# A change to a kernel

A Trainium2 kernel in raw Bass for eight cores. Each change is traced through the code before it is run; then its result is given, and at the end why.

## The inputs

From the reference program:

~~~python
kernel_name = 'mk_seq_postln_d1_jaxref_1024_f1c22a'
~~~

The reference program's inputs, by name, type and shape, before any split over the cores:

~~~text
L0_attn_src: float32 [2, 8192, 1024]
L0_attn_ln1_g: float32 [1024]
L0_attn_ln1_b: float32 [1024]
L0_attn_ln2_g: float32 [1024]
L0_attn_ln2_b: float32 [1024]
L0_attn_W1: float32 [1024, 4096]
L0_attn_b1: float32 [4096]
L0_attn_W2: float32 [4096, 1024]
L0_attn_b2: float32 [1024]
L0_ffn_Wg: float32 [8, 1024]
L0_ffn_bg: float32 [8]
L0_ffn_w1: float32 [8, 2048, 1024]
L0_ffn_w2: float32 [8, 1024, 1024]
~~~

## The kernel

This version passes the check below. Parts that the changes do not touch are left out, as marked.

~~~python
import numpy as np
import ml_dtypes
import concourse.bass as bass
import concourse.mybir as mybir
from concourse.bass_utils import run_bass_kernel_spmd
F32 = mybir.dt.float32
BF16 = mybir.dt.bfloat16
I32 = mybir.dt.int32
U32 = mybir.dt.uint32
AF = mybir.ActivationFunctionType
ALU = mybir.AluOpType
AX = mybir.AxisListType
NCORES = 8
T = 2048
HALO = 256
TH = T + 2 * HALO
D = 1024
DC = 8
H = 16
S = 8192
DFF = 4096
NHC = DFF // 128
NT = T // 128
NKT = TH // 128
NB = NT // 2
E = 8
MDFF = 2048
LN_EPS = 1e-5
CAP = 640
CT = CAP // 128
CH = CAP // 2
NSLOT = E * CAP
ROW = 1088
BIG = 4096.0
W_CT = 512
W_F = 520
W_S = 528
W_T = 536
PRE = (0, 1, 2, 4, 6)
NOS = 5
SBUF_BASE = 16512
SBUF_END = 229376 - 64
class Ctr:
    def __init__(self, nc, name):
        self.h = nc.alloc_semaphore(name)
        self.n = 0
    def inc(self, instr, k=1):
        instr.then_inc(self.h, k)
        self.n += k
        return (self.h, self.n)
    def now(self):
        return (self.h, self.n)
class Bump:
    def __init__(self, lo, hi):
        self.at, self.hi = lo, hi
    def take(self, nbytes):
        o = (self.at + 31) // 32 * 32
        self.at = o + nbytes
        assert self.at <= self.hi, (self.at, self.hi)
        return o
class Builder:
    def __init__(self):
        nc = self.nc = bass.Bass("TRN2", target_bir_lowering=False)
        assert nc.sbuf_base <= SBUF_BASE, nc.sbuf_base
        self.te, self.ve, self.se, self.sy, self.ge = nc.tensor, nc.vector, nc.scalar, nc.sync, nc.gpsimd
# ... lines 66 to 74 left out
        self.moe_entry()
    def wait(self, eng, *toks):
        for tok in toks:
            if tok is None:
                continue
            h, n = tok
            key = (eng.engine, id(h))
            if self.seen.get(key, 0) >= n:
                continue
            self.seen[key] = n
            eng.wait_ge(h, n)
    def dram(self):
        nc = self.nc
        def ext(name, shape, dt=F32):
            return nc.dram_tensor(name, shape, dt, kind="ExternalInput").ap()
        self.d_srcTB = ext("srcTB", [NKT, 128, DC, 128])
        self.d_srcP = ext("srcP", [TH, D])
        self.d_w1 = ext("w1", [D, DFF])
        self.d_w2 = ext("w2", [DFF, D])
# ... lines 94 to 104 left out
        self.d_out = nc.dram_tensor("out", [T, D], F32, kind="ExternalOutput").ap()
        self.d_y = nc.dram_tensor("y_d", [T, D], F32, kind="Internal").ap()
        self.d_acc = nc.dram_tensor("acc_d", [T, D], F32, kind="Internal").ap()
        self.d_pw1 = nc.dram_tensor("pw1_d", [len(PRE), 128, DC, MDFF], BF16, kind="Internal").ap()
        self.d_pw2 = nc.dram_tensor("pw2_d", [len(PRE), 128, DC, D], BF16, kind="Internal").ap()
        self.d_xg = nc.dram_tensor("xg_d", [NSLOT, ROW // 2], I32, kind="Internal").ap()
    def sbuf(self):
        nc = self.nc
        def at(name, shape, dt, off):
            return nc.alloc_sbuf_tensor_at(name, shape, dt, offset=off).ap()
        cb = Bump(SBUF_BASE, SBUF_BASE + 4352)
        def con(name, shape, dt):
            n = int(np.prod(shape[1:])) * (2 if dt == BF16 else 4)
            return at(name, shape, dt, cb.take(n))
        self.IDENT = con("ident_s", [128, 128], BF16)
# ... lines 120 to 127 left out
        self.VONES = con("vones_s", [128, NKT], BF16)
# ... lines 129 to 142 left out
        self.RD = [con(f"rd{k}_s", [128, 6], F32) for k in range(2)]
# ... lines 144 to 163 left out
        RO = W2O + 65536
        self.W1 = at("w1_s", [128, DC, DFF], BF16, W1O)
        self.W2 = at("w2_s", [128, NHC, D], BF16, W2O)
        nb = Bump(RO, SBUF_END)
# ... lines 168 to 173 left out
        RA = nb.at
        a = Bump(RA, SBUF_END)
        self.SRCB = at("srcb", [128, 7, DC, 128], BF16, a.take(7 * 2048))
        self.VTOK = at("vtok", [128, 7, H, 65], BF16, a.take(7 * 2080))
        self.SF = at("sf", [128, 6, D], F32, a.take(6 * 4096))
        x = Bump(W2O + 49152, W2O + 65536)
        self.ES = at("es", [128, 4, 1280], BF16, x.take(4 * 2560))
        self.TMP = at("tmpa", [128, 2, 384], F32, x.take(2 * 1536))
# ... lines 182 to 220 left out
        self.PS = nc.alloc_psum_tensor("ps", [128, 8, 512], F32).ap()
        self.PSB = self.PS.bitcast(BF16)
    def sems(self):
        nc = self.nc
        self.sT, self.sV, self.sS, self.sP = (Ctr(nc, "s_" + x) for x in "tvsp")
        self.cC = Ctr(nc, "c_const")
        self.cI = Ctr(nc, "c_ident")
        self.cKa, self.cKb = Ctr(nc, "c_ka"), Ctr(nc, "c_kb")
        self.cFa, self.cFb = Ctr(nc, "c_fa"), Ctr(nc, "c_fb")
        self.cB2 = Ctr(nc, "c_b2")
        self.cPW = [Ctr(nc, f"c_pw{k}") for k in range(len(PRE))]
        self.cSF = [Ctr(nc, f"c_sf{k}") for k in range(6)]
        self.cK = [Ctr(nc, f"c_k{k}") for k in range(7)]
        self.cYS = [Ctr(nc, f"c_ys{k}") for k in range(3)]
        self.cW1 = Ctr(nc, "c_w1")
        self.cW2 = Ctr(nc, "c_w2")
# ... lines 237 to 251 left out
    def preload_set(self, name):
        from concourse.hw_specs import get_activation_tables
        names = list(get_activation_tables(self.nc.m.arch).keys())
        self.se.add_instruction(mybir.InstLoadActFuncSet(
            name=self.nc.get_next_instruction_name(), act_func_set_id=names.index(name),
            ins=[], outs=[]))
    def stats(self, k, src):
        ve, sV = self.ve, self.sV
        ve.bn_stats(self.ST[k][:, 0:6], src[:, 0:512])
        self.wait(ve, sV.inc(ve.bn_stats(self.ST[k][:, 6:12], src[:, 512:1024])))
        self.wait(ve, sV.inc(ve.bn_aggr(self.MV[k], self.ST[k])))
        return sV.inc(ve.tensor_scalar_add(self.VE[k], self.MV[k][:, 1:2], LN_EPS))
    def rstd(self, k, v_ve):
        self.wait(self.ge, v_ve)
        return self.sP.inc(self.ge.tensor_tensor(self.RS[k], self.VE[k], self.MH, ALU.pow))
    def load_key(self, kt, *free):
        ge = self.ge
        self.wait(ge, *free)
        self.k_tok[kt] = self.cK[kt % 7].inc(ge.dma_start(out=self.SRCB[:, kt % 7], in_=self.d_srcTB[kt]), 16)
    def load_sf(self, kt, *free):
        sy = self.sy
        self.wait(sy, *free)
        self.sf_tok[kt] = self.cSF[kt % 6].inc(
            sy.dma_start(out=self.SF[:, (kt + 4) % 6], in_=self.d_srcP[128 * kt:128 * kt + 128, :]), 16)
    def build_v(self, kt, *free):
        ge, sl = self.ge, kt % 7
        self.wait(ge, *free)
        self.wait(ge, self.sf_tok[kt], self.v_const)
        ge.tensor_copy(self.VTOK[:, sl, :, 64:65], self.VONES[:, kt:kt + 1].unsqueeze(1).broadcast_to([128, H, 1]))
        self.vt_tok[kt] = self.sP.inc(ge.tensor_copy(
            self.VTOK[:, sl, :, 0:64], self.SF[:, (kt + 4) % 6].rearrange("p (h d) -> p h d", h=H)))
    def load_w(self, i):
        if i < 8:
            r = self.d_w1.rearrange("(c p) n -> p c n", p=128)
            self.w1_tok = self.cW1.inc(self.ge.dma_start(out=self.W1[:, i, :], in_=r[:, i, :]), 16)
        else:
            j = 4 * (i - 8)
            r = self.d_w2.rearrange("(c p) n -> p c n", p=128)
            self.w2_tok = self.cW2.inc(self.ge.dma_start(out=self.W2[:, j:j + 4, :], in_=r[:, j:j + 4, :]), 16)
    def prologue(self):
        te, ve, se, sy, ge = self.te, self.ve, self.se, self.sy, self.ge
        self.k_tok, self.sf_tok, self.vt_tok = {}, {}, {}
        for c, hp in ((self.cKa, 0), (self.cKb, 4)):
            tok = c.inc(ge.dma_start(out=self.SRCB[:, 0:5, hp:hp + 4, :],
                                     in_=self.d_srcTB[0:5, :, hp:hp + 4, :].rearrange("k p c n -> p k c n")), 16)
            if hp == 0:
                self.ka_tok = tok
        for kt in range(5):
            self.k_tok[kt] = self.cKb.now()
        v_ident = self.cI.inc(sy.dma_start(out=self.IDENT, in_=self.d_ident), 16)
        self.cC.inc(sy.dma_start(out=self.VONES, in_=self.d_vones), 16)
        self.v_const = self.cC.inc(sy.dma_start(out=self.TRI, in_=self.d_tri), 16)
        rows = self.d_srcP[0:640, :].rearrange("(k p) n -> p k n", p=128)
        for c, lo in ((self.cFa, 0), (self.cFb, 512)):
            c.inc(sy.dma_start(out=self.SF[:, 4:6, lo:lo + 512], in_=rows[:, 0:2, lo:lo + 512]), 16)
            c.inc(sy.dma_start(out=self.SF[:, 0:3, lo:lo + 512], in_=rows[:, 2:5, lo:lo + 512]), 16)
        for kt in range(5):
            self.sf_tok[kt] = self.cFb.now()
        self.load_sf(5)
        self.wait(ge, self.v_const)
        for kt in range(5):
            ge.tensor_copy(self.VTOK[:, kt, :, 64:65], self.VONES[:, kt:kt + 1].unsqueeze(1).broadcast_to([128, H, 1]))
        for half, c in ((0, self.cFa), (1, self.cFb)):
            self.wait(ge, c.now())
            for kt in range(5):
                tok = self.sP.inc(ge.tensor_copy(
                    self.VTOK[:, kt, 8 * half:8 * half + 8, 0:64],
                    self.SF[:, (kt + 4) % 6, 512 * half:512 * half + 512].rearrange("p (h d) -> p h d", h=8)))
                if half == 0:
                    self.va_tok = tok
                else:
                    self.vt_tok[kt] = tok
            if half == 0:
                self.load_key(5)
        self.load_key(6)
        for kt in (6, 7):
            self.load_sf(kt, self.vt_tok[kt - 6])
        ve.memset(self.ONESF, 1.0)
        ve.memset(self.ONESB, 1.0)
        ve.memset(self.MH, -0.5)
        ve.memzero(self.CZ)
        ve.memset(self.CO, 1.0)
        self.wait(ve, v_ident)
        v_id = self.sV.inc(ve.tensor_copy(self.IDENTF, self.IDENT))
        self.preload_set("exp_and_others")
        self.wait(te, self.ka_tok)
        t = self.sT.inc(te.matmul(self.PS[:, 0, :], self.SRCB[0:64, 2, 0, :], self.SRCB[0:64, 0:4, 0, :],
                                  start=True, stop=True))
        self.wait(ve, t)
        v = self.sV.inc(ve.tensor_reduce(self.MROW, self.PS[:, 0, :], AX.X, ALU.max))
        self.wait(te, v, v_id)
        t = self.sT.inc(te.matmul(self.PS[0:1, 1, 0:128], self.MROW, self.IDENTF, is_transpose=True,
                                  start=True, stop=True))
        self.wait(ve, t)
        v = self.sV.inc(ve.tensor_reduce(self.MROW[0:1, :], self.PS[0:1, 1, 0:128], AX.X, ALU.max))
        self.wait(te, v)
        t = self.sT.inc(te.matmul(self.PS[:, 1, 0:1], self.ONESF, self.MROW[0:1, :], start=True, stop=True))
        self.wait(ve, t)
        self.v_negm = self.sV.inc(ve.tensor_scalar(self.NEGM, self.PS[:, 1, 0:1], -1.0, 24.0, ALU.mult, ALU.add))
    def attention(self):
        te, ve, se, sy, ge = self.te, self.ve, self.se, self.sy, self.ge
        sT, sV, sS = self.sT, self.sV, self.sS
        PS, ES = self.PS, self.ES
        NU = NT * 8
        t_qk, t_pv, s_ex, v_mk, v_ev = {}, {}, {}, {}, {}
        self.wait(se, self.v_negm)
        self.wait(ve, self.v_const)
        self.wait(te, self.v_negm)
        tri = self.TRI.unsqueeze(1).broadcast_to([128, 2, 2, 128])
        def qk(n):
            i, hp = divmod(n, 8)
            b0 = 3 * (n % 2)
            if i > 0 or hp == 4:
                self.wait(te, *(self.k_tok[i + j] for j in range(5)))
            if n >= 2:
                self.wait(te, s_ex[n - 2])
            mm = t_e4 = None
            for j, hf in ((4, 0), (1, 1), (0, 0), (2, 1), (1, 0), (3, 1), (2, 0), (4, 1), (3, 0), (0, 1)):
                col = 896 * hf + 128 * j
                if (j, hf) == (0, 1):
                    self.wait(te, t_e4)
                mm = te.matmul(PS[:, b0 + col // 512, col % 512:col % 512 + 128],
                               self.SRCB[64 * hf:64 * hf + 64, (i + j) % 7, hp, :],
                               self.SRCB[64 * hf:64 * hf + 64, (i + 2) % 7, hp, :],
                               start=True, stop=True)
                if t_e4 is None:
                    t_e4 = sT.inc(mm)
            t_qk[n] = sT.inc(mm)
        def ex(n):
            b0 = 3 * (n % 2)
            self.wait(se, t_qk[n])
            if n >= 4:
                self.wait(se, t_pv[n - 4])
            src = bass.AP(PS.tensor, PS.offset + 512 * b0, [[4096, 128], [896, 2], [1, 640]])
            s_ex[n] = sS.inc(se.activation(ES[:, n % 4, :].rearrange("p (h k) -> p h k", h=2), src, AF.Exp,
                                           bias=self.NEGM))
        def mask(n):
            self.wait(ve, s_ex[n])
            e = bass.AP(ES.tensor, ES.offset + (n % 4) * 1280, [[5120, 128], [640, 2], [512, 2], [1, 128]])
            v_mk[n] = sV.inc(ve.tensor_mul(e, e, tri))
        def group(n):
            i, hp = divmod(n, 8)
            return 3 * i + hp // 3
        def pv(n):
            i, hp = divmod(n, 8)
            g = group(n)
            bank = 6 + g % 2
            if i == 0 and hp == 0:
                self.wait(te, self.va_tok)
            if i > 0 or hp == 4:
                self.wait(te, *(self.vt_tok[i + j] for j in range(5)))
            if hp % 3 == 0 and g >= 2:
                self.wait(te, v_ev[g - 2])
            self.wait(te, v_mk[n])
            mm = None
            for hf in range(2):
                c0 = 65 * (2 * (hp % 3) + hf)
                for j in range(5):
                    mm = te.matmul(PS[:, bank, c0:c0 + 65],
                                   ES[:, n % 4, 640 * hf + 128 * j:640 * hf + 128 * j + 128],
                                   self.VTOK[:, (i + j) % 7, 2 * hp + hf, :],
                                   start=(j == 0), stop=(j == 4))
            t_pv[n] = sT.inc(mm)
        def load_consts():
            for out, in_ in ((self.SUT, self.d_sut), (self.B1T, self.d_b1T), (self.MISC, self.d_misc),
                             (self.WG, self.d_wgT.rearrange("(c p) e -> p c e", p=128)),
                             (self.BG, self.d_bg.broadcast_to([128, E]))):
                self.c2_tok = self.cG1.inc(sy.dma_start(out=out, in_=in_), 16)
            self.cG1.inc(sy.dma_start(out=self.G1, in_=self.d_rows[0:1, :].broadcast_to([128, D])), 16)
            self.g1_tok = self.cG1.inc(sy.dma_start(out=self.B1, in_=self.d_rows[1:2, :].broadcast_to([128, D])), 16)
        def evict(n):
            i, hp = divmod(n, 8)
            if hp not in (2, 5, 7):
                return
            g = group(n)
            bank, k = 6 + g % 2, g % 2
            h0 = 6 * (hp // 3)
            nh = 6 if hp != 7 else 4
            p = PS[:, bank, 0:65 * nh].rearrange("p (h c) -> p h c", c=65)
            self.wait(ve, t_pv[n])
            self.wait(ve, sV.inc(ve.reciprocal(self.RD[k][:, 0:nh], p[:, :, 64])))
            tmp = self.TMP[:, k, 0:64 * nh].rearrange("p (h c) -> p h c", c=64)
            v_ev[g] = sV.inc(ve.tensor_mul(tmp, p[:, :, 0:64],
                                           self.RD[k][:, 0:nh].unsqueeze(2).broadcast_to([128, nh, 64])))
            self.wait(ve, v_ev[g], self.sf_tok[i + 2], self.vt_tok[i + 2])
            y = self.SF[:, i % 6, 64 * h0:64 * (h0 + nh)]
            v = sV.inc(ve.tensor_add(y, y, self.TMP[:, k, 0:64 * nh]))
            if hp == 7:
                self.wait(sy, v)
                self.ys_tok[i] = self.cYS[i % 3].inc(
                    sy.dma_start(out=self.d_y[128 * i:128 * i + 128, :], in_=self.SF[:, i % 6]), 16)
                if i == 0:
                    load_consts()
                if i >= 1 and i + 7 < NKT:
                    self.load_sf(i + 7, self.ys_tok[i - 1])
                if i in (3, 4):
                    self.load_u(i - 3)
# ... lines 449 to 451 left out
        for n in range(NU + 4):
            if n < NU:
                qk(n)
                ex(n)
            if 0 <= n - 1 < NU:
                mask(n - 1)
            if 0 <= n - 2 < NU:
                pv(n - 2)
            if 0 <= n - 4 < NU:
                evict(n - 4)
            if n % 8 == 3 and n < NU:
                i = n // 8
                if i + 5 < NKT:
                    self.build_v(i + 5, t_pv[8 * (i - 1) - 1] if i >= 2 else None)
                if i >= 1 and i + 6 < NKT:
                    self.load_key(i + 6, t_qk[8 * i - 1])
                if i < 12:
                    self.load_w(i)
                elif i >= 14:
# ... lines 471 to 481 left out
            if n == NU:
                self.wait(te, s_ex[NU - 2])
                for t in (0, 1):
                    self.prep_ut(t, self.vt_tok[NKT - 1], bank=2 - t)
        self.t_attn = t_pv[NU - 1]
        self.s_attn = s_ex[NU - 1]
        self.v_attn = sV.now()
    def load_u(self, t, *free):
        sy = self.sy
        self.wait(sy, self.ys_tok[t], *free)
        self.u_tok[t] = self.cU[t % 4].inc(sy.dma_start(out=self.U[t % 4], in_=self.d_y[128 * t:128 * t + 128, :]), 16)
    def load_sb(self, t, *free):
        sy = self.sy
        self.wait(sy, *free)
        self.sbl_tok[t] = self.cSB[t % 2].inc(
            sy.dma_start(out=self.SB[t % 2], in_=self.d_srcP[HALO + 128 * t:HALO + 128 * t + 128, :]), 16)
    def add_sb(self, t):
        ve = self.ve
        self.wait(ve, self.sbl_tok[t], self.g2_tok)
        self.v_sba[t] = self.sV.inc(ve.tensor_add(self.SB[t % 2], self.SB[t % 2], self.B2L))
    def prep_stats(self, t):
        self.wait(self.ve, self.u_tok[t])
        k = t % 2
        self.p_r1[t] = self.rstd(k, self.stats(k, self.U[t % 4]))
    def prep_affine(self, t):
        ve, se, ge, sV = self.ve, self.se, self.ge, self.sV
        k, u = t % 2, self.U[t % 4]
        self.wait(ve, self.g1_tok)
        self.wait(ve, sV.inc(ve.scalar_tensor_tensor(u, u, self.MV[k][:, 0:1], self.G1, ALU.subtract, ALU.mult)))
        self.wait(ve, self.p_r1[t])
        self.v_u[t] = sV.inc(ve.scalar_tensor_tensor(u, u, self.RS[k], self.B1, ALU.mult, ALU.add))
    def prep_cast(self, t):
        se = self.se
        self.wait(se, self.v_u[t], self.t_ut.get(t - 1), self.vt_tok[NKT - 1])
        self.s_ub[t] = self.sS.inc(se.copy(self.UBF1 if t == 1 else self.UBF, self.U[t % 4]))
    def transpose8(self, src, *toks, bank=3):
        te = self.te
        self.wait(te, *toks)
        if bank == 3:
            self.wait(te, self.x_bank3)
        mm = None
        for dc in range(DC):
            mm = te.matmul(self.PSB[:, bank, 128 * dc:128 * dc + 128], src[:, 128 * dc:128 * dc + 128], self.IDENT,
                           is_transpose=True, start=True, stop=True)
        return self.sT.inc(mm)
    def prep_ut(self, t, *free, bank=3):
        se = self.se
        self.t_ut[t] = self.transpose8(self.UBF1 if t == 1 else self.UBF, self.s_ub[t], bank=bank)
        self.wait(se, self.t_ut[t], *free)
        c = 128 * (t % 2)
        self.s_ut[t] = self.sS.inc(
            se.copy(self.UT[:, :, c:c + 128], self.PSB[:, bank, :].rearrange("p (c n) -> p c n", c=DC)))
        if bank == 3:
            self.x_bank3 = self.s_ut[t]
    def post(self, t):
        ve, se, sy, sV = self.ve, self.se, self.sy, self.sV
        k, u = 2 + t % 2, self.U[t % 4]
        b = 4 + 2 * (t % 2)
        self.wait(ve, self.t_f2[t], self.s_ub[t])
        self.v_f2[t] = sV.inc(ve.tensor_add(u, u, self.PS[:, b:b + 2, :].rearrange("p b n -> p (b n)")))
        self.wait(ve, self.v_f2[t])
        p = self.rstd(k, self.stats(k, u))
        self.wait(ve, sV.inc(ve.scalar_tensor_tensor(u, u, self.MV[k][:, 0:1], self.G2, ALU.subtract, ALU.mult)))
        self.wait(ve, p, self.v_sba[t])
        self.v_sb[t] = sV.inc(ve.scalar_tensor_tensor(u, u, self.RS[k], self.SB[t % 2], ALU.mult, ALU.add))
        self.wait(ve, self.v_sb[t])
        p = self.rstd(k, self.stats(k, u))
        self.wait(ve, p)
        self.v_x1[t] = sV.inc(ve.tensor_scalar(u, u, self.MV[k][:, 0:1], self.RS[k], ALU.subtract, ALU.mult))
        self.wait(sy, self.v_x1[t])
        self.ac_tok[t] = self.cAC[t % 4].inc(sy.dma_start(out=self.d_acc[128 * t:128 * t + 128, :], in_=u), 16)
        if t + 2 < NT:
            self.load_sb(t + 2, self.v_sb[t])
    def hi_cast(self, t):
        se = self.se
        self.wait(se, self.v_x1[t], self.sc_tok.get(t - 2), self.xi_tok if t % 2 else None)
        self.s_hi[t] = self.sS.inc(se.copy(self.HI[t % 2][:, 0:D], self.U[t % 4]))
    def low(self, t):
        ve = self.ve
        self.wait(ve, self.s_hi[t], self.t_lo.get(t - 1))
        self.v_lo[t] = self.sV.inc(ve.tensor_sub(self.LO, self.U[t % 4], self.HI[t % 2][:, 0:D]))
    def gate_hi(self, t):
        se = self.se
        tok = self.transpose8(self.HI[t % 2], self.s_hi[t])
        self.wait(se, tok, self.t_glo.get(t - 1))
        self.x_bank3 = self.s_ht[t] = self.sS.inc(
            se.copy(self.HT, self.PSB[:, 3, :].rearrange("p (c n) -> p c n", c=DC)))
    def gate_lo(self, t):
        te, se = self.te, self.se
        self.wait(te, self.s_ht[t], self.v_cum.get(t - 1))
        mm = None
        for dc in range(DC):
            mm = te.matmul(self.PS[:, 2, 0:16], self.HT[:, dc, :], self.WGC[:, dc, :], start=(dc == 0), stop=False)
        t_h = self.sT.inc(mm)
        self.t_lo[t] = tok = self.transpose8(self.LO, self.v_lo[t])
        self.wait(se, tok, t_h)
        self.x_bank3 = self.s_lt[t] = self.sS.inc(
            se.copy(self.HT, self.PSB[:, 3, :].rearrange("p (c n) -> p c n", c=DC)))
    def gate_mm(self, t):
        te, ve, se, sV = self.te, self.ve, self.se, self.sV
        g, PS = self.G, self.PS
        self.wait(te, self.s_lt[t])
        mm = None
        for dc in range(DC):
            mm = te.matmul(PS[:, 2, 0:8], self.HT[:, dc, :], self.WGC[:, dc, 0:8], start=False, stop=(dc == DC - 1))
        self.t_glo[t] = self.sT.inc(mm)
        w = lambda ins: self.wait(ve, sV.inc(ins))
        iota = self.MISC[:, 0:16].rearrange("p (a e) -> p a e", a=2)
        self.wait(ve, self.t_glo[t])
        w(ve.tensor_add(g["l1"], PS[:, 2, 8:16], self.BG))
        w(ve.tensor_add(g["lg"], PS[:, 2, 0:8], g["l1"]))
        w(ve.max(g["srt"], g["lg"]))
        sV.inc(ve.tensor_sub(g["df"], g["srt"][:, 1:2], g["srt"][:, 0:1]))
        v_df = sV.now()
        self.wait(se, v_df)
        s_ex = self.sS.inc(se.activation(g["ex"], g["df"], AF.Exp))
        w(ve.max_index(g["ix"], g["srt"], g["lg"]))
        w(ve.tensor_copy(g["ixf"], g["ix"][:, 0:2]))
        w(ve.tensor_tensor(g["oh"], iota, g["ixf"].unsqueeze(2).broadcast_to([128, 2, E]), ALU.is_equal))
        v_ind = sV.inc(ve.tensor_add(g["ind"], g["oh"][:, 0, :], g["oh"][:, 1, :]))
        sV.inc(ve.tensor_tensor(g["mm"][:, 0:1], g["ixf"][:, 0:1], g["ixf"][:, 1:2], ALU.min))
        w(ve.tensor_tensor(g["mm"][:, 1:2], g["ixf"][:, 0:1], g["ixf"][:, 1:2], ALU.max))
        w(ve.tensor_tensor(g["ohm"], iota, g["mm"].unsqueeze(2).broadcast_to([128, 2, E]), ALU.is_equal))
        hii = self.HII[t % 2]
        hif = hii.bitcast(F32)
        self.wait(ve, self.sc_tok.get(t - 2), self.xi_tok if t % 2 else self.v_hi0)
        sV.inc(ve.tensor_scalar(hii[:, W_F:W_F + 16].rearrange("p (a e) -> p a e", a=2), g["ohm"],
                                self.MISC[:, 32 + t:33 + t], BIG, ALU.mult, ALU.add))
        sV.inc(ve.tensor_scalar(hii[:, W_T:W_T + 1], self.MISC[:, 32 + t:33 + t], BIG, None, ALU.add))
        self.wait(ve, s_ex)
        w(ve.tensor_scalar_add(g["df"], g["ex"], 1.0))
        w(ve.reciprocal(g["w"][:, 0:1], g["df"]))
        w(ve.tensor_mul(g["w"][:, 1:2], g["ex"], g["w"][:, 0:1]))
        w(ve.tensor_mul(g["ow"], g["oh"], g["w"].unsqueeze(2).broadcast_to([128, 2, E])))
        w(ve.tensor_add(self.CTALL[:, t, :], g["ow"][:, 0, :], g["ow"][:, 1, :]))
        sV.inc(ve.tensor_copy(hif[:, W_CT:W_CT + 8], self.CTALL[:, t, :]))
        self.v_ind[t] = v_ind
    def gate_cnt(self, t):
        te, ve, ge, sV = self.te, self.ve, self.ge, self.sV
        g, PS = self.G, self.PS
# ... lines 622 to 628 left out
        w(ve.tensor_add(g["sl"], PS[:, 2, 16:24], self.BASEC))
        self.v_cum[t] = sV.inc(ve.tensor_add(self.BASEC, PS[:, 2, 24:32], self.BASEC))
        w(ve.tensor_mul(g["so"], g["oh"], g["sl"].unsqueeze(1).broadcast_to([128, 2, E])))
# ... lines 632 to 638 left out
    def ffn(self):
        te, ve, se, sy, ge = self.te, self.ve, self.se, self.sy, self.ge
        sT, sV, sS = self.sT, self.sV, self.sS
# ... lines 642 to 653 left out
        self.cB2.inc(sy.dma_start(out=self.B2F, in_=self.d_rows[4:5, :].broadcast_to([3, D])), 16)
# ... lines 655 to 668 left out
        lo = self.LO[0:3, :]
        self.wait(ve, self.cB2.now())
        for k in range(3):
            self.wait(ve, sV.inc(ve.tensor_copy(lo, self.B2F)))
# ... lines 673 to 680 left out
        def clear_lists():
            self.wait(se, v_in)
            self.xi_tok = self.cXI.inc(se.dma_start(
                out=self.d_xg.rearrange("(t p) c -> p t c", p=128),
                in_=self.HII[1].unsqueeze(1).broadcast_to([128, NSLOT // 128, ROW // 2])), 16)
# ... lines 686 to 688 left out
        precast = self.precast_list()
        s_h = {}
        for b in range(NB):
# ... lines 692 to 696 left out
            for hc in range(NHC):
# ... lines 698 to 707 left out
                s_h[n] = sS.inc(se.activation(self.HQ[:, hc, :], self.PS[:, bank, 0:256], AF.Relu,
                                              bias=self.B1T[:, hc:hc + 1]))
                self.t_f1end = t1
                if b == 0 and hc == 20:
                    clear_lists()
                if b > 0:
                    if hc == 0:
# ... lines 715 to 734 left out
                    if hc == 28:
                        self.add_sb(ta)
                        self.add_sb(tb)
                    if hc == 4 and precast:
                        precast.pop(0)()
                if more and hc == 15:
                    if b > 0:
                        self.load_u(na, self.ac_tok[pa], self.s_hi[pa], self.v_lo[pa])
                        self.load_u(nb, self.ac_tok[pb], self.s_hi[pb], self.v_lo[pb])
                if more and hc == 22:
                    self.prep_stats(na)
                    self.prep_affine(na)
                if more and hc == 26:
                    self.prep_stats(nb)
                    self.prep_affine(nb)
            self.wait(te, self.w2_tok, v_b2, self.v_attn)
            if not more:
                self.early_expert_loads()
            for k, t in enumerate((ta, tb)):
# ... lines 754 to 761 left out
                for hc in range(NHC):
# ... lines 763 to 770 left out
                    if more and k == 0:
                        if hc == 2:
                            self.prep_cast(na)
                        if hc == 8:
                            self.prep_ut(na, self.t_f1end)
                        if hc == 16:
                            self.prep_cast(nb)
                        if hc == 22:
                            self.prep_ut(nb)
                    if k == 1:
                        if hc == 4 and precast:
                            precast.pop(0)()
                        if hc == 22:
                            self.hi_cast(ta)
                            self.low(ta)
                        if not more and hc == 25:
                            self.gate_hi(ta)
                        if not more and hc == 28:
                            self.gate_lo(ta)
                self.t_f2[t] = sT.inc(mm)
        while precast:
            precast.pop(0)()
        ta, tb = NT - 2, NT - 1
        self.post(tb)
        self.gate_mm(ta)
# ... lines 796 to 803 left out
    def early_expert_loads(self):
        self.e1_tok, self.e2_tok = {}, {}
        self.load_w1e(0, self.t_f1end)
    def precast_list(self):
        ge = self.ge
        def part(x, w, lo, hi):
            def go():
                src, dst = ((self.d_mw1, self.d_pw1), (self.d_mw2, self.d_pw2))[w]
                self.pw_tok[x] = self.cPW[x].inc(ge.dma_start(
                    out=dst[x][:, lo:hi, :],
                    in_=src[PRE[x]].rearrange("(c p) n -> p c n", p=128)[:, lo:hi, :]), 16)
            return go
# ... lines 816 to 820 left out
    def moe_entry(self):
        nc = self.nc
        te, ve, se, sy, ge = self.te, self.ve, self.se, self.sy, self.ge
        sV = self.sV
        g = self.G
        self.preload_set("silu_and_others")
        self.wait(ve, sV.now())
        self.wait(ve, sV.inc(ve.tensor_sub(g["sl"], self.BASEC, self.MISC[:, 24:32])))
        self.wait(ve, sV.inc(ve.tensor_reduce(g["df"], g["sl"], AX.X, ALU.max)))
        v_fl = sV.inc(ve.tensor_scalar(self.FLAG, g["df"], float(CAP), None, ALU.is_gt))
        for eng in (te, ve, se, sy, ge):
            self.wait(eng, v_fl)
        over = nc.values_load(self.FLAG[0:1, 0:1], min_val=0, max_val=1, skip_runtime_bounds_check_because="written as 0 or 1 by is_gt")
        with nc.If(over > 0):
# ... lines 835 to 837 left out
        with nc.Else():
            self.sparse()
    def load_w1e(self, e, *free):
        if e in PRE:
            self.wait(self.sy, self.pw_tok[PRE.index(e)], *free)
            self.e1_tok[e] = self.cE1[e % 2].inc(
                self.sy.dma_start(out=self.W1E[e % 2], in_=self.d_pw1[PRE.index(e)]), 16)
            return []
        def part(c):
            def go():
                self.wait(self.ge, *free)
                self.e1_tok[e] = self.cD1[e % 2].inc(self.ge.dma_start(
                    out=self.W1E[e % 2][:, c:c + 2, :],
                    in_=self.d_mw1[e].rearrange("(c p) n -> p c n", p=128)[:, c:c + 2, :]), 16)
            return go
        return [part(c) for c in (0, 2, 4, 6)]
    def load_w2e(self, e, *free):
        if e in PRE:
            self.wait(self.sy, self.pw_tok[PRE.index(e)], *free)
            self.e2_tok[e] = self.cE2[e % 2].inc(
                self.sy.dma_start(out=self.W2E[e % 2], in_=self.d_pw2[PRE.index(e)]), 16)
            return
        self.wait(self.ge, *free)
        self.e2_tok[e] = self.cD2[e % 2].inc(self.ge.dma_start(
            out=self.W2E[e % 2], in_=self.d_mw2[e].rearrange("(c p) n -> p c n", p=128)), 16)
    def sparse(self):
        te, ve, se, sy, ge = self.te, self.ve, self.se, self.sy, self.ge
        sT, sV, sS, sP = self.sT, self.sV, self.sS, self.sP
        PS, PSB = self.PS, self.PSB
        xg_tok, ga_tok, gs_tok, os_tok = {}, {}, {}, {}
        t_xt, s_xt, t_w1, t_w2, v_y, v_o = {}, {}, {}, {}, {}, {}
        end_b = (self.t_f2end, self.v_cum[NT - 1], self.s_lt[NT - 1], self.sc_tok[NT - 1], self.sc_tok[NT - 2],
                 *(self.ac_tok[t] for t in range(NT - 4, NT)))
        def load_xg(e, *free):
            self.wait(sy, *free)
            xg_tok[e] = self.cXG[e % 2].inc(sy.dma_start(
                out=self.XGI[e % 2],
                in_=self.d_xg[CAP * e:CAP * e + CAP, :].rearrange("(t p) c -> p t c", p=128)), 16)
# ... lines 876 to 998 left out
                    def finish(gi=gi, sl=sl, q=q, p_r=p_r, k=k, t=t, e=e):
                        o = gi % NOS
                        self.wait(ve, p_r, os_tok.get(gi - NOS))
                        v_o[gi] = sV.inc(ve.tensor_scalar(self.OS[o], self.GA[sl], self.MV[q][:, 0:1], self.RS[q],
                                                          ALU.subtract, ALU.mult))
                        self.wait(ge, v_o[gi])
                        os_tok[gi] = self.cOS[o].inc(ge.indirect_dma_start(
                            out=self.d_out, out_offset=bass.IndirectOffsetOnAxis(ap=self.XGI[k][:, t, W_S + e:W_S + e + 1], axis=0),
                            in_=self.OS[o], in_offset=None, bounds_check=self.r_tok, oob_is_err=False), 16)
# ... lines 1008 to 1021 left out
        for c in self.cGS:
            self.wait(ge, c.now())
    def dense(self):
        nc = self.nc
        te, ve, se, sy, ge = self.te, self.ve, self.se, self.sy, self.ge
        fT, fV, fS, fP = (Ctr(nc, "f_" + x) for x in "tvsp")
        fD, fO = Ctr(nc, "f_d"), Ctr(nc, "f_o")
        PS, PSB = self.PS, self.PSB
# ... lines 1030 to 1032 left out
        for eng in (te, ve, se, sy, ge):
            self.wait(eng, *end_b)
        self.wait(ge, *self.e1_tok.values(), *self.e2_tok.values())
        W1E, W2E = self.W1E[0], self.W2E[0]
        o_tok = t_end = v_end = None
        for c in range(4):
            rows = self.d_acc[512 * c:512 * c + 512, :].rearrange("(t p) n -> p t n", p=128)
            self.wait(ge, t_end, v_end, o_tok)
            fD.inc(ge.dma_start(out=self.FX, in_=rows), 16)
            self.wait(ge, fD.now())
            d_x = fD.inc(ge.dma_start(out=self.FY, in_=rows), 16)
            self.wait(te, d_x)
            for t in range(4):
                if t:
                    self.wait(te, fS.now())
                mm = None
                for dc in range(DC):
# ... lines 1050 to 1052 left out
                fS.inc(se.copy(self.FXT[:, :, 128 * t:128 * t + 128],
                               PSB[:, 0, :].rearrange("p (c n) -> p c n", c=DC)))
            self.wait(te, fS.now())
            for e in range(E):
                self.wait(ge, t_end, v_end, d_x)
                fD.inc(ge.dma_start(out=W1E, in_=self.d_mw1[e].rearrange("(c p) n -> p c n", p=128)), 16)
                self.wait(ge, fD.now())
                d_w = fD.inc(ge.dma_start(out=W2E, in_=self.d_mw2[e].rearrange("(c p) n -> p c n", p=128)), 16)
                self.wait(te, d_w, v_end)
                for j in range(DC):
                    if j:
                        self.wait(te, fV.now())
                    mm = None
                    for x in range(2):
# ... lines 1067 to 1071 left out
                    if j:
                        self.wait(se, fV.now())
                    s = fS.inc(se.activation(self.FSG, PS[:, 0, :], AF.Silu))
                    self.wait(ve, s, tt)
                    fV.inc(ve.tensor_mul(self.FA[:, j, :], self.FSG, PS[:, 1, :]))
                self.wait(te, fV.now())
                for t in range(4):
                    if t:
                        self.wait(te, fV.now())
                    mm = None
                    for hf in range(2):
# ... lines 1083 to 1104 left out
_NC_CACHE = {}
def get_nc():
    if "nc" not in _NC_CACHE:
        _NC_CACHE["nc"] = Builder().nc
    return _NC_CACHE["nc"]
def make_inputs(core, X):
    bf = ml_dtypes.bfloat16
    b, t0 = core // 4, 2048 * (core % 4)
    src = np.asarray(X["L0_attn_src"][b], np.float32)
    pad = np.zeros((TH, D), np.float32)
    lo, hi = max(0, t0 - HALO), min(S, t0 + T + HALO)
    pad[lo - (t0 - HALO):hi - (t0 - HALO)] = src[lo:hi]
    srcTB = np.ascontiguousarray(pad.reshape(NKT, 128, DC, 128).transpose(0, 3, 2, 1))
    inside = (np.arange(TH) + t0 - HALO >= 0) & (np.arange(TH) + t0 - HALO < S)
    vones = inside.reshape(NKT, 128).T.astype(np.float32).astype(bf)
    k = np.arange(128)[:, None]
# ... lines 1121 to 1123 left out
    misc[:, 0:16] = np.tile(np.arange(8), 2)[None, :]
    misc[0:3, 16:19] = np.eye(3)
    misc[:, 24:32] = (np.arange(8) * CAP)[None, :]
    misc[:, 32:48] = np.arange(16)[None, :] * 128 + np.arange(128)[:, None] - BIG
    f = lambda n: np.asarray(X[n], np.float32)
    return {
        "srcTB": srcTB,
        "srcP": pad,
        "w1": np.ascontiguousarray(f("L0_attn_W1")),
        "w2": np.ascontiguousarray(f("L0_attn_W2")),
# ... lines 1134 to 1146 left out
def kernel(**inputs):
    nc = get_nc()
    in_maps = [make_inputs(c, inputs) for c in range(NCORES)]
    res = run_bass_kernel_spmd(nc, in_maps, core_ids=list(range(NCORES)))
    out = np.empty((2, S, D), np.float32)
    for c in range(NCORES):
        b, t0 = c // 4, 2048 * (c % 4)
        out[b, t0:t0 + T] = np.asarray(res.results[c]["out"])
    return out
~~~

## The check

Each version is built for the chip and then run in the instruction-level simulator with its race detector on. The run must end, and the outputs must be finite and agree with the reference within bounds. A version can fail by a data race, a semaphore race, a deadlock, NaN or inf, wrong values, a read of memory that it has not written, or a refusal by the build. The simulator fills memory that was never written with NaN and refuses most reads of bytes that still belong to an earlier tile.

## Change 1, to the kernel above

~~~diff
--- before.py
+++ after.py
@@ -36,7 +36,7 @@
 W_F = 520
 W_S = 528
 W_T = 536
-PRE = (0, 1, 2, 4, 6)
+PRE = (0, 1, 3, 5)
 NOS = 5
 SBUF_BASE = 16512
 SBUF_END = 229376 - 64
@@ -87,7 +87,6 @@
         nc = self.nc
         def ext(name, shape, dt=F32):
             return nc.dram_tensor(name, shape, dt, kind="ExternalInput").ap()
-        self.d_srcTB = ext("srcTB", [NKT, 128, DC, 128])
         self.d_srcP = ext("srcP", [TH, D])
         self.d_w1 = ext("w1", [D, DFF])
         self.d_w2 = ext("w2", [DFF, D])
@@ -225,12 +224,10 @@
         self.sT, self.sV, self.sS, self.sP = (Ctr(nc, "s_" + x) for x in "tvsp")
         self.cC = Ctr(nc, "c_const")
         self.cI = Ctr(nc, "c_ident")
-        self.cKa, self.cKb = Ctr(nc, "c_ka"), Ctr(nc, "c_kb")
         self.cFa, self.cFb = Ctr(nc, "c_fa"), Ctr(nc, "c_fb")
         self.cB2 = Ctr(nc, "c_b2")
         self.cPW = [Ctr(nc, f"c_pw{k}") for k in range(len(PRE))]
         self.cSF = [Ctr(nc, f"c_sf{k}") for k in range(6)]
-        self.cK = [Ctr(nc, f"c_k{k}") for k in range(7)]
         self.cYS = [Ctr(nc, f"c_ys{k}") for k in range(3)]
         self.cW1 = Ctr(nc, "c_w1")
         self.cW2 = Ctr(nc, "c_w2")
@@ -264,10 +261,18 @@
     def rstd(self, k, v_ve):
         self.wait(self.ge, v_ve)
         return self.sP.inc(self.ge.tensor_tensor(self.RS[k], self.VE[k], self.MH, ALU.pow))
-    def load_key(self, kt, *free):
-        ge = self.ge
-        self.wait(ge, *free)
-        self.k_tok[kt] = self.cK[kt % 7].inc(ge.dma_start(out=self.SRCB[:, kt % 7], in_=self.d_srcTB[kt]), 16)
+    def key_blocks(self, kt, hp, n, bank, col):
+        mm = None
+        for j in range(n):
+            mm = self.te.matmul(self.PSB[:, bank, col + 128 * j:col + 128 * j + 128],
+                                self.VTOK[:, kt % 7, 2 * (hp + j):2 * (hp + j) + 2, 0:64], self.IDENT,
+                                is_transpose=True, start=True, stop=True)
+        return self.sT.inc(mm)
+    def key_copy(self, eng, ctr, kt, hp, n, bank, col, *toks):
+        self.wait(eng, *toks)
+        dst = self.SRCB[:, kt % 7, hp:hp + n, :]
+        src = self.PSB[:, bank, col:col + 128 * n].rearrange("p (c k) -> p c k", c=n)
+        return ctr.inc(eng.tensor_copy(dst, src) if eng is self.ve else eng.copy(dst, src))
     def load_sf(self, kt, *free):
         sy = self.sy
         self.wait(sy, *free)
@@ -291,13 +296,6 @@
     def prologue(self):
         te, ve, se, sy, ge = self.te, self.ve, self.se, self.sy, self.ge
         self.k_tok, self.sf_tok, self.vt_tok = {}, {}, {}
-        for c, hp in ((self.cKa, 0), (self.cKb, 4)):
-            tok = c.inc(ge.dma_start(out=self.SRCB[:, 0:5, hp:hp + 4, :],
-                                     in_=self.d_srcTB[0:5, :, hp:hp + 4, :].rearrange("k p c n -> p k c n")), 16)
-            if hp == 0:
-                self.ka_tok = tok
-        for kt in range(5):
-            self.k_tok[kt] = self.cKb.now()
         v_ident = self.cI.inc(sy.dma_start(out=self.IDENT, in_=self.d_ident), 16)
         self.cC.inc(sy.dma_start(out=self.VONES, in_=self.d_vones), 16)
         self.v_const = self.cC.inc(sy.dma_start(out=self.TRI, in_=self.d_tri), 16)
@@ -317,13 +315,10 @@
                 tok = self.sP.inc(ge.tensor_copy(
                     self.VTOK[:, kt, 8 * half:8 * half + 8, 0:64],
                     self.SF[:, (kt + 4) % 6, 512 * half:512 * half + 512].rearrange("p (h d) -> p h d", h=8)))
-                if half == 0:
-                    self.va_tok = tok
-                else:
+                if half:
                     self.vt_tok[kt] = tok
             if half == 0:
-                self.load_key(5)
-        self.load_key(6)
+                self.va_tok = tok
         for kt in (6, 7):
             self.load_sf(kt, self.vt_tok[kt - 6])
         ve.memset(self.ONESF, 1.0)
@@ -334,7 +329,11 @@
         self.wait(ve, v_ident)
         v_id = self.sV.inc(ve.tensor_copy(self.IDENTF, self.IDENT))
         self.preload_set("exp_and_others")
-        self.wait(te, self.ka_tok)
+        self.wait(te, self.va_tok, v_ident)
+        t_k = [self.key_blocks(kt, 0, 4, kt, 0) for kt in range(5)]
+        self.k_half = [self.key_copy(*((ve, self.sV) if kt % 2 else (se, self.sS)), kt, 0, 4, kt, 0, t_k[kt])
+                       for kt in range(5)]
+        self.wait(te, *self.k_half)
         t = self.sT.inc(te.matmul(self.PS[:, 0, :], self.SRCB[0:64, 2, 0, :], self.SRCB[0:64, 0:4, 0, :],
                                   start=True, stop=True))
         self.wait(ve, t)
@@ -353,7 +352,7 @@
         sT, sV, sS = self.sT, self.sV, self.sS
         PS, ES = self.PS, self.ES
         NU = NT * 8
-        t_qk, t_pv, s_ex, v_mk, v_ev = {}, {}, {}, {}, {}
+        t_qk, t_pv, s_ex, v_mk, v_ev, t_kb, v_kc = {}, {}, {}, {}, {}, {}, {}
         self.wait(se, self.v_negm)
         self.wait(ve, self.v_const)
         self.wait(te, self.v_negm)
@@ -364,7 +363,11 @@
             if i > 0 or hp == 4:
                 self.wait(te, *(self.k_tok[i + j] for j in range(5)))
             if n >= 2:
-                self.wait(te, s_ex[n - 2])
+                self.wait(te, s_ex[n - 2], v_kc.get(n - 2))
+            kt = i + 5
+            if kt < NKT and 3 <= hp < 7:
+                self.wait(te, self.vt_tok[kt])
+                t_kb[n] = self.key_blocks(kt, 2 * (hp - 3), 2, b0 + 1, 256)
             mm = t_e4 = None
             for j, hf in ((4, 0), (1, 1), (0, 0), (2, 1), (1, 0), (3, 1), (2, 0), (4, 1), (3, 0), (0, 1)):
                 col = 896 * hf + 128 * j
@@ -385,6 +388,20 @@
             src = bass.AP(PS.tensor, PS.offset + 512 * b0, [[4096, 128], [896, 2], [1, 640]])
             s_ex[n] = sS.inc(se.activation(ES[:, n % 4, :].rearrange("p (h k) -> p h k", h=2), src, AF.Exp,
                                            bias=self.NEGM))
+        def second_halves():
+            free = None
+            self.wait(te, self.vt_tok[4])
+            for kt in range(5):
+                eng, ctr = (ve, sV) if kt % 2 else (se, sS)
+                if kt >= 2:
+                    self.wait(te, self.k_tok[kt - 2])
+                t = self.key_blocks(kt, 4, 4, 7, 512 * (kt % 2))
+                self.k_tok[kt] = self.key_copy(eng, ctr, kt, 4, 4, 7, 512 * (kt % 2), t)
+        def key_part(n):
+            if n in t_kb:
+                i, hp = divmod(n, 8)
+                v_kc[n] = self.key_copy(ve, sV, i + 5, 2 * (hp - 3), 2, 3 * (n % 2) + 1, 256, t_kb[n], s_ex[n])
+                self.k_tok[i + 5] = v_kc[n]
         def mask(n):
             self.wait(ve, s_ex[n])
             e = bass.AP(ES.tensor, ES.offset + (n % 4) * 1280, [[5120, 128], [640, 2], [512, 2], [1, 128]])
@@ -402,6 +419,8 @@
                 self.wait(te, *(self.vt_tok[i + j] for j in range(5)))
             if hp % 3 == 0 and g >= 2:
                 self.wait(te, v_ev[g - 2])
+            if g == 1:
+                self.wait(te, self.k_tok[3], self.k_tok[4])
             self.wait(te, v_mk[n])
             mm = None
             for hf in range(2):
@@ -453,18 +472,20 @@
             if n < NU:
                 qk(n)
                 ex(n)
+            if n == 1:
+                second_halves()
             if 0 <= n - 1 < NU:
+                key_part(n - 1)
                 mask(n - 1)
             if 0 <= n - 2 < NU:
                 pv(n - 2)
             if 0 <= n - 4 < NU:
                 evict(n - 4)
+            if n % 8 == 0 and n < NU and n // 8 + 5 < NKT:
+                i = n // 8
+                self.build_v(i + 5, t_pv[8 * (i - 1) - 1] if i >= 2 else None)
             if n % 8 == 3 and n < NU:
                 i = n // 8
-                if i + 5 < NKT:
-                    self.build_v(i + 5, t_pv[8 * (i - 1) - 1] if i >= 2 else None)
-                if i >= 1 and i + 6 < NKT:
-                    self.load_key(i + 6, t_qk[8 * i - 1])
                 if i < 12:
                     self.load_w(i)
                 elif i >= 14:
@@ -708,7 +729,7 @@
                 s_h[n] = sS.inc(se.activation(self.HQ[:, hc, :], self.PS[:, bank, 0:256], AF.Relu,
                                               bias=self.B1T[:, hc:hc + 1]))
                 self.t_f1end = t1
-                if b == 0 and hc == 20:
+                if b == 0 and hc == 8:
                     clear_lists()
                 if b > 0:
                     if hc == 0:
@@ -735,18 +756,16 @@
                     if hc == 28:
                         self.add_sb(ta)
                         self.add_sb(tb)
-                    if hc == 4 and precast:
-                        precast.pop(0)()
-                if more and hc == 15:
-                    if b > 0:
+                    if hc == 26:
+                        for go in precast[2 * b - 2:2 * b]:
+                            go()
+                    if more and hc == 2:
                         self.load_u(na, self.ac_tok[pa], self.s_hi[pa], self.v_lo[pa])
+                    if more and hc == 15:
                         self.load_u(nb, self.ac_tok[pb], self.s_hi[pb], self.v_lo[pb])
                 if more and hc == 22:
                     self.prep_stats(na)
                     self.prep_affine(na)
-                if more and hc == 26:
-                    self.prep_stats(nb)
-                    self.prep_affine(nb)
             self.wait(te, self.w2_tok, v_b2, self.v_attn)
             if not more:
                 self.early_expert_loads()
@@ -773,13 +792,13 @@
                             self.prep_cast(na)
                         if hc == 8:
                             self.prep_ut(na, self.t_f1end)
-                        if hc == 16:
+                            self.prep_stats(nb)
+                            self.prep_affine(nb)
+                        if hc == 20:
                             self.prep_cast(nb)
-                        if hc == 22:
+                        if hc == 27:
                             self.prep_ut(nb)
                     if k == 1:
-                        if hc == 4 and precast:
-                            precast.pop(0)()
                         if hc == 22:
                             self.hi_cast(ta)
                             self.low(ta)
@@ -788,8 +807,6 @@
                         if not more and hc == 28:
                             self.gate_lo(ta)
                 self.t_f2[t] = sT.inc(mm)
-        while precast:
-            precast.pop(0)()
         ta, tb = NT - 2, NT - 1
         self.post(tb)
         self.gate_mm(ta)
@@ -1114,7 +1131,6 @@
     pad = np.zeros((TH, D), np.float32)
     lo, hi = max(0, t0 - HALO), min(S, t0 + T + HALO)
     pad[lo - (t0 - HALO):hi - (t0 - HALO)] = src[lo:hi]
-    srcTB = np.ascontiguousarray(pad.reshape(NKT, 128, DC, 128).transpose(0, 3, 2, 1))
     inside = (np.arange(TH) + t0 - HALO >= 0) & (np.arange(TH) + t0 - HALO < S)
     vones = inside.reshape(NKT, 128).T.astype(np.float32).astype(bf)
     k = np.arange(128)[:, None]
@@ -1127,7 +1143,6 @@
     misc[:, 32:48] = np.arange(16)[None, :] * 128 + np.arange(128)[:, None] - BIG
     f = lambda n: np.asarray(X[n], np.float32)
     return {
-        "srcTB": srcTB,
         "srcP": pad,
         "w1": np.ascontiguousarray(f("L0_attn_W1")),
         "w2": np.ascontiguousarray(f("L0_attn_W2")),
~~~

### Trace

1. Hunks in order.
- `PRE` goes from 5 experts to 4, which resizes `d_pw1`, `d_pw2` and `cPW`.
- `srcTB` is dropped as input, in `dram` and in `make_inputs`. Semaphores `cKa`, `cKb` and `cK` go.
- `load_key` is replaced by `key_blocks` (TensorE transposes of VTOK into PSB) and `key_copy` (VectorE or ScalarE, PSB to SRCB).
- Prologue: first key halves for kt 0..4 use banks 0..4.
- Attention: `qk` adds transposes in bank b0+1. `second_halves` uses bank 7. `key_part` copies, `pv` adds a wait at g == 1, and `build_v` moves from n%8 == 3 to n%8 == 0.
- FFN: `clear_lists` moves to hc 8. Precasts are issued in pairs, and `load_u`, `prep_stats`, `prep_affine`, `prep_cast` and `prep_ut` are moved.

2. PRE. The printed loads use `e in PRE` and `PRE.index(e)`, and the DRAM shapes follow `len(PRE)`. The precast slices `precast[2*b-2:2*b]` for b = 1..7 cover 14 items. The list length and the remaining expert scheduling are in omitted lines of `precast_list` and `sparse`, so whether 14 covers everything is left undecided.

3. Do the transposes give the old SRCB contents? `srcTB` was [kt, d, c, token]. `VTOK[:, kt%7, 2c:2c+2, 0:64]` is 128 tokens by 128 features of chunk c, cast to bf16 by GpSimd. Its transpose is [feature, token], and `key_copy` puts it at `SRCB[:, kt%7, c, :]`. The layout agrees. The output is bf16, unit step and 128 long, so the pairing rule of PE transposes is met. The VONES column 64 is excluded by 0:64.

4. Prologue. TensorE waits for `va_tok`, the last half-0 cast of kt 4, and for `v_ident`. Heads 0..7 are written, which is what chunks 0..3 need. Each kt has its own bank, kt 0..4 in 0..4, with 512 bf16 elements = 1024 bytes. ScalarE copies kt 0, 2, 4 and VectorE copies 1, 3, each in a bank nobody else touches then. `self.wait(te, *self.k_half)` precedes the MROW matmul into bank 0 and the later ones into bank 1. The old `ka_tok` wait is thereby replaced. The ScalarE copies follow the preload, and copy is in every table set.

5. `qk` with its key transposes. At n = 3: i = 0, kt = 5, b0 = 3, so bank 4, bf16 columns 256..511, i.e. fp32 128..255. The scores use flat columns 0..639 and 896..1535, which in the middle bank are 0..127 and 384..511. No bytes are shared, and `ex` reads only the score ranges. A later `start=True` clears bits, not data, so the transposed blocks survive. The transposes use all 128 rows, while the following (4,0) score matmul uses rows 0..63 of that same range, so the two overlap in the array and MATMULs start and complete in program order. The (0,1) matmul waits on `t_e4`, issued after them.

6. `key_part(3)` runs at loop n = 4. Its VectorE copy waits for `t_kb[3]` and `s_ex[3]`, so ScalarE has left bank 4. `qk(5)` waits for `s_ex[3]` and `v_kc[3]` before writing banks 3..5 again. SRCB slot 5 is first read by tile 1: `qk(8)` waits for `k_tok[5]`, set to `v_kc[6]` by then. Middle trip i = 7: kt 12 goes to slot 5, last used by tile 5's window 5..9, whose scores finished before. Last: i = 14 gives kt 19, and i = 15 makes none.

7. `build_v` at n = 8i. For i = 2 it waits for `t_pv[7]`, traced at n = 9. `sf_tok` 5, 6, 7 come from the prologue. For i = 3, `sf_tok[8]` comes from evicting tile 1 at n = 19, before 24. Then `qk(8i+3)` finds `vt_tok[i+5]`. GpSimd depends on older TensorE work only, so no cycle appears.

8. `second_halves`, at n = 1 after `ex(1)`. TensorE waits for `vt_tok[4]`, then the loop runs:
- kt 0: four transposes into bank 7, bf16 0..511, token t0. ScalarE waits t0 and copies that half.
- kt 1: `if kt >= 2` is false, so TensorE has no wait. Four transposes go into bank 7, bf16 512..1023, token t1. VectorE waits t1 and copies.
- kt 2: TensorE waits only for `k_tok[0]`, then writes bank 7, lower half.
- kt 3 waits `k_tok[1]`, upper half. kt 4 waits `k_tok[2]`, lower half.

9. Does anything order the kt 0 ScalarE read of bank 7 against the kt 1 TensorE write of bank 7? The read starts once t0 fires. The kt 1 transposes follow t0's instruction directly on TensorE, with no semaphore between. Both cover all four quadrants. The halves are disjoint bytes, yet the Trainium skill's PSUM page says two engines in one bank and quadrant collide whichever columns they touch, and that the guard must be by bank. A column split protects nothing.

10. The same holds further on. The kt 2 write waits for ScalarE's `k_tok[0]` but not for VectorE's copy of kt 1 (`k_tok[1]`) in the same bank. ScalarE's copy of kt 0 and VectorE's of kt 1 may also read together, since VectorE waits only t1. Token `k_tok[kt-2]` always covers the same half, never the other one. Step 4 used a bank per kt, and step 6 held VectorE behind `s_ex[n]`; here no such separation exists. The `g == 1` wait on `k_tok[3]` and `k_tok[4]` concerns only the later PV use of bank 7.

11. FFN moves. `prep_stats(nb)` and `prep_affine(nb)` now precede `prep_cast(nb)` at hc 20, with `prep_ut(nb)` at 27; `prep_cast(nb)` waits `t_ut[na]`, set at hc 8. `load_u(na)` at hc 2 needs `ac_tok[pa]`, whose position lies in omitted lines, so it cannot be settled. `clear_lists` waits for `v_in`, whose producer is also not shown.

12. Weighing. Layout, slot reuse and the per-tile key path close. What stands is bank 7 in `second_halves`: TensorE writes one half while ScalarE or VectorE reads the other, with no wait either way, early in attention and independent of data. The forecast is a PSUM bank conflict reported by the race detector. The remaining doubt is whether the detector counts disjoint columns of a bank, plus the unseen FFN lines.

Verdict before the run: it fails with a data race (chance of passing: 17 in 100).

### Result

The version was refused by the build.

~~~text
AssertionError: matmul: the stationary operand (lhsT) lowers to [[7280, 128], [65, 2], [1, 64]], which must be a [K, M] pattern with exactly one free dimension (got 3 dims including the partition dim); slice or rearrange lhsT so its free dims merge (the compiler back end: "RHS AP can only have one free dimension")
  line 1125, in get_nc: _NC_CACHE["nc"] = Builder().nc
  line 72, in __init__: self.prologue()
  line 333, in prologue: t_k = [self.key_blocks(kt, 0, 4, kt, 0) for kt in range(5)]
  line 267, in key_blocks: mm = self.te.matmul(self.PSB[:, bank, col + 128 * j:col + 128 * j + 128],
~~~

## Trying a fix

The build refuses `lhsT` `[[7280, 128], [65, 2], [1, 64]]`. 7280 is VTOK's row, 7 * 16 * 65; 65 is the head pitch, 2 the pair of heads and 64 the features kept. Since 65 differs from 64, the two free dims cannot merge. The change's `key_blocks` passes that slice as stationary operand. The repair has to give one free dim while keeping column 64 for `pv`: transpose each head alone, the even one to partitions 0..63 and the odd one to 64..127, which rebuilds SRCB's feature order. Repacking VTOK would disturb `pv`. All three callers share `key_blocks`. Steps 8 to 10 also hold: `second_halves` guards bank 7 by halves, so each TensorE write must wait for the preceding copy.

~~~diff
--- before.py
+++ after.py
@@ -265,7 +265,8 @@
         mm = None
         for j in range(n):
-            mm = self.te.matmul(self.PSB[:, bank, col + 128 * j:col + 128 * j + 128],
-                                self.VTOK[:, kt % 7, 2 * (hp + j):2 * (hp + j) + 2, 0:64], self.IDENT,
-                                is_transpose=True, start=True, stop=True)
+            for hf in range(2):
+                mm = self.te.matmul(self.PSB[64 * hf:64 * hf + 64, bank, col + 128 * j:col + 128 * j + 128],
+                                    self.VTOK[:, kt % 7, 2 * (hp + j) + hf, 0:64], self.IDENT,
+                                    is_transpose=True, start=True, stop=True)
         return self.sT.inc(mm)
     def key_copy(self, eng, ctr, kt, hp, n, bank, col, *toks):
@@ -394,6 +395,6 @@
             for kt in range(5):
                 eng, ctr = (ve, sV) if kt % 2 else (se, sS)
-                if kt >= 2:
-                    self.wait(te, self.k_tok[kt - 2])
+                if kt >= 1:
+                    self.wait(te, self.k_tok[kt - 1])
                 t = self.key_blocks(kt, 4, 4, 7, 512 * (kt % 2))
                 self.k_tok[kt] = self.key_copy(eng, ctr, kt, 4, 4, 7, 512 * (kt % 2), t)
~~~

Each stationary slice is now 128 by 64 with unit step, and the two outputs fill disjoint quadrants, so the copies find all 128 partitions written by the last increment. In bank 7 every write follows the previous copy, and the chain ends in tokens that need no later TensorE work. Risks are the column tile at partition 64 in transpose mode and the left-out FFN and expert lines that use the shorter `PRE`. The printed orders close, so passing is more likely than not. Chance of passing: 72 in 100.

The patched version passed the check.

The run confirms that one head per transpose, written to 64 partitions, is accepted and computes rightly in the check; it was not run on a chip. It cures the refusal, at the price of twice as many transposes. The `kt - 1` wait gives up overlap in `second_halves`. No run tested that hunk alone, so it is not proven needed. "must wait for the preceding copy" is too strong: separate banks would also do.

## Why change 1 failed

The rule that decides the case comes from the message: a stationary operand may have exactly one free dimension. In `VTOK` every head keeps its ones column behind its values, so two neighbouring heads never form one run. In the printed lines before the change, TensorE read `VTOK` only as the moving operand of `pv`, one head at a time. The keys came already transposed from `srcTB`, so those lines never made a slice of `VTOK` stationary.

On a chip. The build refuses this version, so no program exists and nothing reaches a chip.

The trace in hindsight. Step 3 went wrong. It checked the layout of `VTOK[:, kt%7, 2c:2c+2, 0:64]` as data and remarked that "The VONES column 64 is excluded by 0:64", but it never counted the free dims of the stationary operand. The passing code was a hint: its stationary slices of SRCB, ES, HT and MROW are single runs, and the two-dim `self.SRCB[0:64, 0:4, 0, :]` stands only as moving operand.

Steps 8 to 10 named a second fault, bank 7 written by TensorE while ScalarE or VectorE reads its other half. The printed lines and the Trainium skill's PSUM page support it as a hazard. No run showed it: the build stopped first, and the patched version already waits for the preceding copy.

Step 12 was wrong to say that layout and the per-tile key path close, since `qk` too calls `key_blocks` with the refused operand. It never weighed a refusal by the build, which was certain on every schedule, and so forecast a data race.

To carry over. When a change gives a matmul or transpose a new stationary operand, write out its step and count pairs and check that the free dims merge into one, since outside DoubleRow the build refuses more than one. Padding between the pieces of a buffer is one way in which they fail to merge.
